# Deeper software pipeline for the expert tiles: work split between engines, PSUM bank plan, scatter order and weight prefetch order

A Trainium2 kernel in raw Bass, reviewed for correctness before it was run.

## The reference

~~~python
import numpy as np
import jax
import jax.numpy as jnp
def _softmax(x, axis=-1):
    return jax.nn.softmax(x, axis=axis)
def _gelu(x):
    return jax.nn.gelu(x, approximate=True)
def _silu(x):
    return jax.nn.silu(x)
def _sigmoid(x):
    return jax.nn.sigmoid(x)
def _layernorm(x, axis=-1, eps=1e-05):
    m = jnp.mean(x, axis=axis, keepdims=True)
    v = jnp.var(x, axis=axis, keepdims=True)
    return (x - m) / jnp.sqrt(v + eps)
def _scatter_add(tgt, idx, src, axis=0):
    return tgt.at[idx].add(src)
def _segment_sum(src, seg, n):
    return jax.ops.segment_sum(src, seg, n)
kernel_name = 'mk_macaron_d1_jaxref_r8_f661d2'
def setup_inputs(seed: int=0):
    np.random.seed(seed)
    _w = jnp.asarray
    def _L0_attn_setup():
        import jax, jax.numpy as jnp
        import numpy as np
        W_SEG = 256
        R = 4
        H = 16
        key = jax.random.key(seed)
        k0, k1, k2 = jax.random.split(key, 3)
        B, S, Hid = (2, 1024, 128)
        X = jax.random.normal(k0, (B, S, Hid), dtype=jnp.float32)
        Wq = jax.random.normal(k1, (Hid, Hid), dtype=jnp.float32) * 0.02
        bq = jnp.zeros((Hid,), jnp.float32)
        Wkv = jax.random.normal(k2, (Hid, 2 * Hid), dtype=jnp.float32) * 0.02
        bkv = jnp.zeros((2 * Hid,), jnp.float32)
        return {'X': X, 'Wq': Wq, 'bq': bq, 'Wkv': Wkv, 'bkv': bkv}
    _L0_attn_in = _L0_attn_setup()
    def _L0_ffn_setup():
        import jax, jax.numpy as jnp
        import numpy as np
        B, S, D, H, E = (4, 256, 128, 512, 8)
        key = jax.random.key(seed)
        ks = jax.random.split(key, 8)
        s_d = 1.0 / np.sqrt(D)
        s_h = 1.0 / np.sqrt(H)
        return {'x': jax.random.normal(ks[0], (B, S, D), dtype=jnp.float32), 'gate_w': jax.random.uniform(ks[1], (E, D), jnp.float32, -s_d, s_d), 'gate_b': jax.random.uniform(ks[2], (E,), jnp.float32, -s_d, s_d), 'w1': jax.random.uniform(ks[3], (E, H, D), jnp.float32, -s_d, s_d), 'b1': jax.random.uniform(ks[4], (E, H), jnp.float32, -s_d, s_d), 'w2': jax.random.uniform(ks[5], (E, D, H), jnp.float32, -s_h, s_h), 'b2': jax.random.uniform(ks[6], (E, D), jnp.float32, -s_h, s_h)}
    _L0_ffn_in = _L0_ffn_setup()
    _d = {'L0_attn_X': _L0_attn_in['X'], 'L0_attn_Wq': _L0_attn_in['Wq'], 'L0_attn_bq': _L0_attn_in['bq'], 'L0_attn_Wkv': _L0_attn_in['Wkv'], 'L0_attn_bkv': _L0_attn_in['bkv'], 'L0_ffn_gate_w': _L0_ffn_in['gate_w'], 'L0_ffn_gate_b': _L0_ffn_in['gate_b'], 'L0_ffn_w1': _L0_ffn_in['w1'], 'L0_ffn_b1': _L0_ffn_in['b1'], 'L0_ffn_w2': _L0_ffn_in['w2'], 'L0_ffn_b2': _L0_ffn_in['b2']}
    _x0 = _d['L0_attn_X']
    _d['L0_attn_X'] = jax.random.normal(jax.random.fold_in(jax.random.key(seed), 1), (32, 256, 128), dtype=_x0.dtype)
    del _x0
    return _d
def reference(L0_attn_X, L0_attn_Wq, L0_attn_bq, L0_attn_Wkv, L0_attn_bkv, L0_ffn_gate_w, L0_ffn_gate_b, L0_ffn_w1, L0_ffn_b1, L0_ffn_w2, L0_ffn_b2):
    def _L0_attn_ref(X, Wq, bq, Wkv, bkv):
        import jax, jax.numpy as jnp
        import numpy as np
        W_SEG = 256
        R = 4
        H = 16
        B, S, Hid = X.shape
        D = Hid // H
        num_points = W_SEG // R
        num_seg = S // W_SEG
        scale = 1.0 / np.sqrt(D).astype(np.float32)
        q = (X @ Wq + bq).reshape(B, S, H, D)
        kv = (X @ Wkv + bkv).reshape(B, S, 2, H, D)
        k, v = (kv[:, :, 0], kv[:, :, 1])
        base = (jnp.arange(num_seg)[:, None] * W_SEG + jnp.arange(num_points)[None, :] * R).reshape(-1)
        shift = jnp.arange(H) % R
        idx = base[None, :] + shift[:, None]
        Tq = idx.shape[1]
        idxT = idx.T
        head_ix = jnp.arange(H)[None, :]
        sq = q[:, idxT, head_ix, :]
        sk = k[:, idxT, head_ix, :]
        sv = v[:, idxT, head_ix, :]
        sq = sq.reshape(B, num_seg, num_points, H, D)
        sk = sk.reshape(B, num_seg, num_points, H, D)
        sv = sv.reshape(B, num_seg, num_points, H, D)
        scores = jnp.einsum('bsqhd,bskhd->bshqk', sq, sk) * scale
        probs = jax.nn.softmax(scores, axis=-1)
        ctx = jnp.einsum('bshqk,bskhd->bsqhd', probs, sv)
        ctx = ctx.reshape(B, Tq, H, D)
        out = jnp.zeros((B, S, H, D), ctx.dtype).at[:, idxT, head_ix, :].set(ctx)
        return out.reshape(B, S, Hid)
    def _L0_ffn_ref(x, gate_w, gate_b, w1, b1, w2, b2):
        import jax, jax.numpy as jnp
        import numpy as np
        B, S, D, H, E = (4, 256, 128, 512, 8)
        b, s, d = x.shape
        xf = x.reshape(-1, d)
        logits = xf @ gate_w.T + gate_b
        top1 = jnp.argmax(logits, axis=-1)
        out = jnp.zeros_like(xf)
        n_experts = w1.shape[0]
        for e in range(n_experts):
            h = jax.nn.relu(xf @ w1[e].T + b1[e])
            y = h @ w2[e].T + b2[e]
            out = out + jnp.where((top1 == e)[:, None], y, jnp.zeros((), y.dtype))
        return out.reshape(b, s, d)
    x = L0_attn_X
    x = x + 0.5 * _L0_ffn_ref(_layernorm(x, axis=-1), L0_ffn_gate_w, L0_ffn_gate_b, L0_ffn_w1, L0_ffn_b1, L0_ffn_w2, L0_ffn_b2)
    x = x + _L0_attn_ref(_layernorm(x, axis=-1), L0_attn_Wq, L0_attn_bq, L0_attn_Wkv, L0_attn_bkv)
    x = x + 0.5 * _L0_ffn_ref(_layernorm(x, axis=-1), L0_ffn_gate_w, L0_ffn_gate_b, L0_ffn_w1, L0_ffn_b1, L0_ffn_w2, L0_ffn_b2)
    return x
_drawn_inputs = setup_inputs
def setup_inputs(seed=0):
    import zlib
    import numpy as np
    out = dict(_drawn_inputs(seed))
    spreads = {'L0_attn_bq': (0.0, 0.8), 'L0_attn_bkv': (0.0, 0.1)}
    factors = {'L0_attn_Wq': 8.0, 'L0_attn_Wkv': 2.919}
    for name, (base, spread) in spreads.items():
        noise = np.random.default_rng([zlib.crc32(name.encode()), seed]).standard_normal(out[name].shape)
        drawn = base * np.exp(spread * noise) if base else spread * noise
        out[name] = jnp.asarray(drawn.astype(out[name].dtype))
    for name, factor in factors.items():
        out[name] = (out[name] * factor).astype(out[name].dtype)
    return out
~~~

## The kernel before

This version passed the check below.

Parts that the change does not touch are left out, as marked.

~~~python
from contextlib import ExitStack
import numpy as np
import concourse.bass as bass
from concourse import mybir
ALU = mybir.AluOpType
ACT = mybir.ActivationFunctionType
AX = mybir.AxisListType
ENGINE = mybir.EngineType
F32 = mybir.dt.float32
BF16 = mybir.dt.bfloat16
I32 = mybir.dt.int32
U32 = mybir.dt.uint32
P = 128
HEADS, HEAD_DIM, R = 16, 8, 4
CLASS_HEADS = HEADS // R
CLASS_CH = CLASS_HEADS * HEAD_DIM
ROWS = CLASS_HEADS // 2
PAIR = 2 * (HEAD_DIM + 1)
TOKENS_MAX = 8192
REGION = TOKENS_MAX // P + 1
SLOTS_MAX = 40
C_IDENT, C_TRI, C_IOTA, C_LOWER, C_HEAD, C_SLOT, C_REGION, C_EXPERT, C_END = (
# ... lines 23 to 36 left out
def macaron_kernel(nc, x, w_qkv, b_qkv, gate_w, gate_b, w1, b1, w2, b2, consts, out):
    TOKENS, D = x.shape
    E = gate_w.shape[1]
    HID = w1.shape[2]
    HC = HID // P
    CHUNKS = TOKENS // (P * R)
    TILES = TOKENS // P
# ... lines 44 to 47 left out
    LAST = 3
    QUAD, QUADS = 4, 10
    RING = QUAD * QUADS
    WORK = TILES + E - 1
    SLOTS = -(-WORK // QUAD) * QUAD
    spans = {}
    for f in range(2):
        at = 0
        for g in range(1, LAST + 1):
# ... lines 57 to 59 left out
            at = end
    list_no = {k: i for i, k in enumerate(spans)}
    def table_slots(k):
        return -(-spans[k][1] // QUAD) * QUAD - spans[k][0]
    W = D + 8
    C_MEAN, C_RSTD, C_TOKEN = D, D + 1, D + 7
    STATS = 6
    OUT_W = D + STATS
    NOBODY = 1 << 20
    PACK = HID + HC + D
    WEIGHT_SLOTS = 6
    HC_ACT = 3
    SEQ = P // 2
    EPS = 1e-5
    SCALE = float(1.0 / np.sqrt(HEAD_DIM))
    QKV = 3 * CLASS_CH
    QKVG = QKV + E
    TG_MAX = max(chunks for _, chunks in groups.values()) * R
    sorted_rows = nc.dram_tensor("sorted_rows", ((1 + E * REGION) * P, W), F32, kind="Internal").ap()
    sorted_tiles = sorted_rows.rearrange("(n p) w -> n p w", p=P)
    x1 = nc.dram_tensor("x1", (TOKENS, OUT_W), F32, kind="Internal").ap()
# ... lines 81 to 86 left out
    TN_MAX = max(norms.values()) * R
    STEPS = range(-3, CHUNKS + 2)
    stream = [("ffn0", c) for c in range(CHUNKS)]
    for j in STEPS:
        stream += [("attn", j + 3)] * (j + 3 < CHUNKS)
    stream_no = {step: n for n, step in enumerate(stream)}
    def stream_bank(n):
        return n % 2 if stream[n][0] == "ffn0" else 0
    pool_order = []
    for f in range(2):
        early = [("rows", (f, g), t) for g in range(LAST) for t in range(groups[f, g][1] * R)]
        final = [("rows", (f, LAST), t) for t in range(groups[f, LAST][1] * R)]
        outs = [("out", f, i) for i in range(WORK)]
        ahead = (0, 12)[f]
        pool_order += early + outs[:ahead]
        for row, tile in zip(final, outs[ahead:ahead + len(final)]):
            pool_order += [row, tile]
        pool_order += outs[ahead + len(final):]
    pool_no = {item: q for q, item in enumerate(pool_order)}
    RANK_TILE = 14
    def number(f, i):
        return f * WORK + i
    def ring(f, i):
        return (f * SLOTS + i) % RING
    def quad_of(f, i):
        return (f * SLOTS + i) // QUAD % QUADS
    def quad_count(f, i):
        q = (f * SLOTS + i) // QUAD
        return sum(min(QUAD, WORK - (m * QUAD) % SLOTS) for m in range(q % QUADS, q + 1, QUADS))
    def ring_before(f, i):
        s = f * SLOTS + i + QUAD - 1 - RING
        if s < 0:
            return None
        return (s // SLOTS, min(s % SLOTS, WORK - 1))
    with ExitStack() as ctx:
        def sb(name, shape, dt=F32):
            return ctx.enter_context(nc.sbuf_tensor(name, shape, dt))
        def sem(name):
            return ctx.enter_context(nc.semaphore(name))
        bank = [ctx.enter_context(nc.psum_tensor(f"bank{i}", [P, 512], F32)) for i in range(2)]
        classes = ctx.enter_context(nc.psum_tensor("classes", [P, R, 512], F32))
        bank += [classes[:, r, :] for r in range(R)]
        bank += [ctx.enter_context(nc.psum_tensor(f"bank{i}", [P, 512], F32)) for i in range(6, 8)]
# ... lines 130 to 192 left out
        tile_of = [sb(f"tile_of{f}", [P, SLOTS], I32) for f in range(2)]
        expert_of = [sb(f"expert_of{f}", [P, SLOTS], I32) for f in range(2)]
        pad_row = [sb(f"pad_row{f}", [P, E], I32) for f in range(2)]
        tile_rows = sb("tile_rows", [P, RING, W])
        tile_no = tile_rows[:].bitcast(U32)[:, :, C_TOKEN:C_TOKEN + 1]
        y_rows = sb("y_rows", [P, RING, OUT_W])
        stage_w = sb("stage_w", [P, WEIGHT_SLOTS, PACK])
        x_stage = sb("x_stage", [P, 2, D])
        xT = sb("xT", [P, 2, P])
        hT = sb("hT", [P, 2, HC, P])
        residual = sb("residual", [P, 2, D])
        V_SLOTS = 3
        qkv = sb("qkv", [P, R, QKV])
        qk = sb("qk", [P, 2, R, CLASS_CH])
        q_T = sb("q_T", [P, P])
        k_by_head = sb("k_by_head", [P, CLASS_HEADS, P])
        v_pairs = sb("v_pairs", [P, V_SLOTS, R, ROWS, 2, PAIR])
# ... lines 210 to 213 left out
        attended = sb("attended", [P, 2, R * CLASS_HEADS, HEAD_DIM])
        consts_loaded, weights_loaded = sem("consts_loaded"), sem("weights_loaded")
        x_loaded = [sem(f"x_loaded{c}") for c in range(CHUNKS)]
        pack_loaded, w2_loaded = sem("pack_loaded"), sem("w2_loaded")
# ... lines 218 to 222 left out
        fillers_made, fillers_stored = sem("fillers_made"), sem("fillers_stored")
        blocks_cleared = sem("blocks_cleared")
        v_done = sem("v_done")
        var_ready, std_ready, rstd_ready = sem("var_ready"), sem("std_ready"), sem("rstd_ready")
        xc_done, xc_copied = sem("xc_done"), sem("xc_copied")
        logits_done, logits_taken = sem("logits_done"), sem("logits_taken")
        onehot_ready, ranks_done = sem("onehot_ready"), sem("ranks_done")
        routed, tabled = sem("routed"), sem("tabled")
        landed = [sem(f"landed{s}") for s in range(2)]
        pads_stored = sem("pads_stored")
        rows_loaded = [sem(f"rows_loaded{q}") for q in range(QUADS)]
        w_staged = [sem(f"w_staged{w}") for w in range(WEIGHT_SLOTS)]
        x_staged, xT_done, xT_copied = sem("x_staged"), sem("xT_done"), sem("xT_copied")
        h_a_done, h_v_done, relu_a, relu_v = sem("h_a_done"), sem("h_v_done"), sem("relu_a"), sem("relu_v")
        y_done, residual_ready, y_ready = sem("y_done"), sem("residual_ready"), sem("y_ready")
        y_summed = sem("y_summed")
        qkv_done, qkv_scaled, qk_ready, v_ready = sem("qkv_done"), sem("qkv_scaled"), sem("qk_ready"), sem("v_ready")
        qkT_done, q_ready, k_ready = sem("qkT_done"), sem("q_ready"), sem("k_ready")
        scores_done, shifted, exp_done = sem("scores_done"), sem("shifted"), sem("exp_done")
        probsT_done, probsT_copied = sem("probsT_done"), sem("probsT_copied")
        ctx_done, ctx_used, x2_ready = sem("ctx_done"), sem("ctx_used"), sem("x2_ready")
        block = ctx.enter_context(nc.Block())
        def logits_bank(k):
            return bank[2 + k[1] % 2] if k[0] == 0 else bank[3][:, 256:512]
        def ranks_of(k):
            n = (groups[k][1] * R + 1) * E
            if k[0] == 0:
                return bank[6 + k[1] % 2][:, 0:n]
            if k[1] == LAST:
                return bank[7][:, 0:n]
            return bank[4][:, 256:256 + n]
        def wait_landed(eng, q):
            for m in (q - 1, q):
                if m >= 0:
                    eng.wait_ge(landed[m % 2], 16 * (m // 2 + 1))
        def load4(eng, which, table, i, top):
            _, values = nc.values_load_multi_w_load_instructions(
                table[0:1, i:i + QUAD], engines=(which,), min_val=0, max_val=top,
                skip_runtime_bounds_check_because="list_tiles makes them, within the tables for any routing")
            return values
        @block.sync
        def _(sp):
            for c in range(CHUNKS):
                sp.dma_start(x_sb[:, c * R:(c + 1) * R, 0:D], x_chunks[:, c]).then_inc(x_loaded[c], 16)
            sp.dma_start(w_pack[:, :, 0:HID], w1).then_inc(pack_loaded, 16)
            sp.dma_start(w_pack[:, :, HID:HID + HC], b1.rearrange("p (e c) -> p e c", c=HC)).then_inc(pack_loaded, 16)
            sp.dma_start(w_pack[:, :, HID + HC:PACK], b2.partition_broadcast(P)).then_inc(pack_loaded, 16)
            sp.dma_start(w2_sb[:], w2).then_inc(w2_loaded, 16)
            for r in range(R):
                for h in range(CLASS_HEADS):
                    row, channel = r * CLASS_CH + h * HEAD_DIM, (h * R + r) * HEAD_DIM
                    sp.dma_start(gate_rows[row:row + HEAD_DIM, :],
                                 gate_w[channel:channel + HEAD_DIM, :]).then_inc(gate_rows_loaded, 16)
            sp.wait_ge(fillers_made, 2)
            sp.dma_start(sorted_tiles[0], filler[:]).then_inc(fillers_stored, 16)
            sp.wait_ge(fillers_stored, 16)
            sp.wait_ge(pack_loaded, 48)
            def load_rows(f, i, n):
                before_these = ring_before(f, i)
                if before_these:
                    wait_landed(sp, pool_no["out", *before_these])
                at = load4(sp, ENGINE.SP, tile_of[f], i, E * REGION)
                for j in range(n):
                    s = ring(f, i + j)
                    sp.dma_start(tile_rows[:, s:s + 1, :],
                                 sorted_tiles[bass.ds(at[j], 1)].rearrange("n p w -> p n w")
                                 ).then_inc(rows_loaded[quad_of(f, i)], 16)
            def stage_weights(f, i, n):
                expert = load4(sp, ENGINE.SP, expert_of[f], i, E - 1)
                for j in range(n):
                    m = number(f, i + j)
                    if m >= WEIGHT_SLOTS:
                        freed = m - WEIGHT_SLOTS + 1
                        sp.wait_ge(h_v_done, freed)
                        sp.wait_ge(relu_a, freed)
                        sp.wait_ge(relu_v, freed)
                        sp.wait_ge(residual_ready, freed)
                    w = m % WEIGHT_SLOTS
                    sp.dma_start(stage_w[:, w:w + 1, :],
                                 w_pack[:, bass.ds(expert[j], 1), :]).then_inc(w_staged[w], 16)
            def store_pads(f):
                sp.wait_ge(tabled, list_no[f, LAST] + 1)
                for i in range(0, E, QUAD):
                    at = load4(sp, ENGINE.SP, pad_row[f], i, (1 + (E - 1) * REGION) * P + TOKENS)
                    for j in range(QUAD):
                        sp.dma_start(sorted_rows[bass.ds(at[j], P), :], filler[:]).then_inc(pads_stored, 16)
            for f in range(2):
                for g in range(1, LAST + 1):
                    lo, hi = spans[f, g]
                    quads = [(i, min(QUAD, hi - i)) for i in range(lo, hi, QUAD)]
                    sp.wait_ge(tabled, list_no[f, g] + 1)
                    stage_weights(f, *quads[0])
                    wait_landed(sp, pool_no["rows", (f, g), groups[f, g][1] * R - 1])
                    if g == LAST:
                        sp.wait_ge(pads_stored, 16 * E * (f + 1))
                    load_rows(f, *quads[0])
                    for q in range(1, len(quads) + 1):
                        if q < len(quads):
                            load_rows(f, *quads[q])
                        if q >= 2:
                            stage_weights(f, *quads[q - 1])
                        if g == LAST - 1 and q == len(quads):
                            store_pads(f)
                if f == 0:
                    wait_landed(sp, pool_no["out", 0, WORK - 1])
                    for c in range(CHUNKS):
                        sp.dma_start(x_sb[:, c * R:(c + 1) * R, 0:OUT_W], x1_chunks[:, c]).then_inc(x_loaded[c], 16)
            wait_landed(sp, pool_no["out", 1, WORK - 1])
        @block.gpsimd
        def _(pool):
# ... lines 333 to 340 left out
            nc.gpsimd.memset(v_pairs[:], 0.0).then_inc(blocks_cleared, 1)
            pool.wait_ge(blocks_cleared, 2)
            for h in range(2):
                s = slice(h * SEQ, (h + 1) * SEQ)
                at = h * (HEAD_DIM + 1) + HEAD_DIM
                for slot in range(V_SLOTS):
                    columns = v_pairs[s, slot, :, :, :, at:at + 1].rearrange("p r w b o -> p r (w b o)")
                    nc.gpsimd.memset(columns, 1.0).then_inc(blocks_cleared, 1)
            pool.wait_ge(blocks_cleared, 2 + 2 * V_SLOTS)
            pool.wait_ge(numbered, 2)
            for q, item in enumerate(pool_order):
                if item[0] == "rows":
                    _, k, t = item
                    if t == 0:
                        pool.wait_ge(routed, phase_no[k] + 1)
                    if q >= 2:
                        pool.wait_ge(landed[q % 2], 16 * (q // 2))
                    pool.indirect_dma_start(
                        out=sorted_rows, out_offset=bass.IndirectOffsetOnAxis(ap=rows[k][:, t:t + 1], axis=0),
                        in_=x_sb[:, groups[k][0] * R + t, :], in_offset=None).then_inc(landed[q % 2], 16)
                else:
                    _, f, i = item
                    s = ring(f, i)
                    pool.wait_ge(y_ready, number(f, i) + 1)
                    pool.wait_ge(landed[q % 2], 16 * (q // 2))
                    pool.indirect_dma_start(
                        out=(x1, out)[f], out_offset=bass.IndirectOffsetOnAxis(ap=tile_no[:, s, :], axis=0),
                        in_=y_rows[:, s, 0:(OUT_W, D)[f]], in_offset=None, bounds_check=TOKENS - 1,
                        oob_is_err=False).then_inc(landed[q % 2], 16)
        @block.scalar
        def _(act):
            act.dma_start(cst[:], consts).then_inc(consts_loaded, 16)
            act.dma_start(gate_sb[:], gate_w).then_inc(weights_loaded, 16)
            act.dma_start(gate_b_sb[:], gate_b.partition_broadcast(P)).then_inc(weights_loaded, 16)
            act.dma_start(wqkv_sb[:], w_qkv).then_inc(weights_loaded, 16)
            act.dma_start(bqkv_sb[:], b_qkv.partition_broadcast(P)).then_inc(weights_loaded, 16)
            def deviation(step):
                act.wait_ge(var_ready, norm_no[step] + 1)
                n = norms[step] * R
                nc.scalar.activation(std[:, 0:n], var[:, 0:n], ACT.Sqrt, bias=eps[:]).then_inc(std_ready, 1)
            def copy_chunk(use, c):
                n = stream_no[use, c]
                act.wait_ge(xc_done, n + 1)
                nc.scalar.activation(xc_T[:, n % 2, :, :], bank[stream_bank(n)][:, :], ACT.Copy).then_inc(xc_copied, 1)
            def experts(f, chores):
                def copy_xT(i):
                    n = number(f, i)
                    act.wait_ge(xT_done, n + 1)
                    nc.scalar.activation(xT[:, n % 2, :], bank[6][:, n % 2 * P:(n % 2 + 1) * P],
                                         ACT.Copy).then_inc(xT_copied, 1)
                def relu(i):
                    n = number(f, i)
                    act.wait_ge(h_a_done, n + 1)
                    for c in range(HC_ACT):
                        bias = stage_w[:, n % WEIGHT_SLOTS, HID + c:HID + c + 1]
                        last = nc.scalar.activation(hT[:, n % 2, c, :], bank[n % 2][:, c * P:(c + 1) * P], ACT.Relu,
                                                    bias=bias)
                    last.then_inc(relu_a, 1)
                copy_xT(0)
                for i in range(WORK):
                    relu(i)
                    if i + 1 < WORK:
                        copy_xT(i + 1)
                    if i in chores:
                        chores[i]()
            def attention_step(j):
                if 0 <= j + 2 < CHUNKS:
                    n = j + 2
                    act.wait_ge(qkv_done, n + 1)
                    if n >= 1:
                        act.wait_ge(v_ready, n)
                    if ("attn", n) in norms:
                        act.wait_ge(rstd_ready, norm_no["attn", n] + 1)
                    for r in range(R):
                        i = n * R + r
                        nc.scalar.activation(qkv[:, r, :], bank[1][:, r * QKVG:r * QKVG + QKV], ACT.Copy,
                                             scale=rstd_a[:, i:i + 1])
                    nc.scalar.activation(raw_x1[:, n * R:(n + 1) * R, :],
                                         bank[1][:, 0:R * QKVG].rearrange("p (r n) -> p r n", r=R)[:, :, QKV:QKVG],
                                         ACT.Copy).then_inc(qkv_scaled, 1)
                if j + 3 < CHUNKS:
                    copy_chunk("attn", j + 3)
                if 0 <= j < CHUNKS:
                    for s in range(2):
                        act.wait_ge(probsT_done, 2 * j + s + 1)
                        nc.scalar.activation(probsT[:, 4 * s:4 * s + 4, :], bank[6 + s][:, :],
                                             ACT.Copy).then_inc(probsT_copied, 1)
                if 0 <= j + 2 < CHUNKS:
                    act.wait_ge(qkT_done, j + 3)
                    nc.scalar.activation(q_T[:], bank[1][:, 0:P], ACT.Copy).then_inc(q_ready, 1)
                    for h in range(CLASS_HEADS):
                        last = nc.scalar.activation(k_by_head[:, h, :], bank[1][:, P:2 * P], ACT.Copy,
                                                    scale=head_mask[:, h:h + 1])
                    last.then_inc(k_ready, 1)
                if 0 <= j - 1 < CHUNKS:
                    act.wait_ge(att_T_done, j)
                    nc.scalar.activation(att_T[:], bank[0][:, 0:P], ACT.Copy).then_inc(att_T_copied, 1)
                if 0 <= j + 1 < CHUNKS:
                    for s in range(2):
                        act.wait_ge(shifted, 2 * (j + 1) + s + 1)
                        part = probs[:, (j + 1) % 2, 2 * s:2 * s + 2, :]
                        nc.scalar.activation(part, part, ACT.Exp, scale=SCALE).then_inc(exp_done, 1)
            act.wait_ge(eps_made, 1)
            for c in range(CHUNKS):
                copy_chunk("ffn0", c)
                for g, (at, chunks) in enumerate(groups[0, g] for g in range(LAST + 1)):
                    if c == min(at + chunks, CHUNKS - 1):
                        deviation(("ffn0", at))
            act.wait_ge(pack_loaded, 48)
            experts(0, {})
            act.wait_ge(blocks_cleared, 2 + 2 * V_SLOTS)
            copy_chunk("attn", 0)
            deviation(("attn", 0))
            for j in STEPS:
                if j > STEPS[0]:
# ... lines 456 to 464 left out
        def _(dve):
            count = [0]
            def done(ins):
                count[0] += 1
                return ins.then_inc(v_done, 1)
            def own():
                dve.wait_ge(v_done, count[0])
# ... lines 472 to 474 left out
            def centre():
                dve.wait_ge(means_done, 1)
                nc.vector.tensor_tensor(gate_c[:], gate_sb[:], bank[4][:, 0:E], ALU.subtract).then_inc(centred, 1)
                done(nc.vector.tensor_copy(gate_mean[:], bank[4][:, 0:E]))
                nc.vector.tensor_tensor(wqkv_c[:, :, 0:QKV], wqkv_sb[:],
                                        bank[5][:, 0:R * QKV].rearrange("p (r n) -> p r n", r=R),
                                        ALU.subtract).then_inc(centred, 1)
                dve.wait_ge(centred, 2)
                nc.vector.tensor_copy(wqkv_c[:, :, QKV:QKVG],
                                      gate_c[:].unsqueeze(1).to_broadcast([P, R, E])).then_inc(centred, 1)
            def gate_for_attention():
# ... lines 486 to 488 left out
                for r in range(R):
                    s = slice(r * CLASS_CH, (r + 1) * CLASS_CH)
                    nc.vector.tensor_tensor(gate_by_class[s, r, :], gate_rows[s, :], gate_mean[s, :],
                                            ALU.subtract).then_inc(gate_ready, 1)
            def moments(use, c):
                for i in range(c * R, (c + 1) * R):
                    done(nc.vector.bn_stats(stats[use][:, i, :], x_sb[:, i, 0:D]))
            def variance(step):
# ... lines 497 to 513 left out
                nc.vector.scalar_tensor_tensor(out=var[:, 0:n], in0=m2[:, 0:n], scalar=1.0 / D, in1=square[:, 0:n],
                                               op0=ALU.mult, op1=ALU.add).then_inc(var_ready, 1)
            def invert(step):
                use, at = step
# ... lines 518 to 590 left out
            def list_tiles(k):
# ... lines 592 to 640 left out
                if g != LAST:
                    done(nc.vector.tensor_tensor(next_tile[:], next_tile[:], used[:], ALU.add))
                own()
                dve.sem_inc(tabled, 1)
                yield
            def whole(steps):
                for _ in steps:
                    pass
            def experts(f, chores):
                def stage(i):
                    n, s = number(f, i), ring(f, i)
                    dve.wait_ge(rows_loaded[quad_of(f, i)], 16 * quad_count(f, i))
                    if n >= 2:
                        dve.wait_ge(xT_done, n - 1)
                    nc.vector.tensor_scalar(x_stage[:, n % 2, :], tile_rows[:, s, 0:D], tile_rows[:, s, C_MEAN:C_MEAN + 1],
                                            tile_rows[:, s, C_RSTD:C_RSTD + 1], ALU.subtract,
                                            ALU.mult).then_inc(x_staged, 1)
                def relu(i):
                    n = number(f, i)
                    dve.wait_ge(h_v_done, n + 1)
                    for c in range(HC_ACT, HC):
                        bias = stage_w[:, n % WEIGHT_SLOTS, HID + c:HID + c + 1]
                        last = nc.vector.tensor_scalar(hT[:, n % 2, c, :],
                                                       bank[2 + n % 2][:, (c - HC_ACT) * P:(c - HC_ACT + 1) * P],
                                                       bias, 0.0, ALU.add, ALU.max)
                    last.then_inc(relu_v, 1)
                def add_residual(i):
                    n, s = number(f, i), ring(f, i)
                    dve.wait_ge(w_staged[n % WEIGHT_SLOTS], 16 * (n // WEIGHT_SLOTS + 1))
                    nc.vector.scalar_tensor_tensor(
                        out=residual[:, n % 2, :], in0=stage_w[:, n % WEIGHT_SLOTS, HID + HC:PACK], scalar=0.5,
                        in1=tile_rows[:, s, 0:D], op0=ALU.mult, op1=ALU.add).then_inc(residual_ready, 1)
                def take_output(i):
                    n, s = number(f, i), ring(f, i)
                    dve.wait_ge(y_done, n + 1)
                    dve.wait_ge(residual_ready, n + 1)
                    summed = y_summed if f == 0 else y_ready
                    nc.vector.scalar_tensor_tensor(
                        out=y_rows[:, s, 0:D], in0=bank[4 + n % 2][:, 0:D], scalar=0.5, in1=residual[:, n % 2, :],
                        op0=ALU.mult, op1=ALU.add).then_inc(summed, 1)
                def take_moments(i):
                    n, s = number(f, i), ring(f, i)
                    dve.wait_ge(y_summed, n + 1)
                    nc.vector.bn_stats(y_rows[:, s, D:OUT_W], y_rows[:, s, 0:D]).then_inc(y_ready, 1)
                stage(0)
                stage(1)
                for i in range(WORK):
                    relu(i)
                    if i + 2 < WORK:
                        stage(i + 2)
                    if i >= 1:
                        take_output(i - 1)
                    if i >= 2:
                        dve.wait_ge(y_summed if f == 0 else y_ready, number(f, i - 1))
                    add_residual(i)
                    if f == 0 and i >= 1:
                        take_moments(i - 1)
                    for step in chores.get(i, ()):
                        next(step)
                take_output(WORK - 1)
                if f == 0:
                    take_moments(WORK - 1)
            def attention_step(j):
                if 0 <= j - 1 < CHUNKS:
                    n = j - 1
                    dve.wait_ge(ctx_done, n + 1)
                    if n >= 2:
                        dve.wait_ge(att_T_done, n - 1)
                    mine = attended[:, n % 2]
                    got = bank[6][:, 0:R * ROWS * PAIR].rearrange("p (w d) -> p w d", d=HEAD_DIM + 1)
                    done(nc.vector.reciprocal(inv_sum[:], got[:, :, HEAD_DIM]))
                    own()
                    nc.vector.tensor_tensor(mine, got[:, :, 0:HEAD_DIM],
                                            inv_sum[:].unsqueeze(2).to_broadcast([P, R * CLASS_HEADS, HEAD_DIM]),
                                            ALU.mult).then_inc(ctx_used, 1)
                    dve.wait_ge(ctx_used, n + 1)
                    chunk = x_sb[:, n * R:(n + 1) * R, :]
                    theirs = bass.AP(chunk.tensor, chunk.offset,
                                     [chunk.ap[0], [W + HEAD_DIM, R], [R * HEAD_DIM, CLASS_HEADS], [1, HEAD_DIM]])
                    nc.vector.tensor_tensor(theirs, theirs, mine.rearrange("p (r h) d -> p r h d", r=R),
                                            ALU.add).then_inc(x2_ready, 1)
                    dve.wait_ge(x2_ready, n + 1)
                    moments("ffn1", n)
# ... lines 724 to 733 left out
                def shift(s):
# ... lines 735 to 739 left out
                    nc.vector.tensor_tensor(
                        probs[:, n % 2, 2 * s:2 * s + 2, :].rearrange("p r (h q) -> p r h q", q=SEQ), sc,
                        m.unsqueeze(3).to_broadcast([P, 2, CLASS_HEADS, SEQ]), ALU.subtract).then_inc(shifted, 1)
                if 0 <= j + 1 < CHUNKS:
                    shift(0)
                if 0 <= j + 2 < CHUNKS:
                    n = j + 2
                    dve.wait_ge(qkv_scaled, n + 1)
                    nc.vector.tensor_tensor(qk[:].rearrange("p s r n -> p r s n"),
                                            qkv[:, :, 0:2 * CLASS_CH].rearrange("p r (s n) -> p r s n", s=2),
                                            bqkv_sb[:, :, 0:2 * CLASS_CH].rearrange("p r (s n) -> p r s n", s=2),
                                            ALU.add).then_inc(qk_ready, 1)
                if 0 <= j + 1 < CHUNKS:
                    shift(1)
# ... lines 754 to 794 left out
            variance(("ffn0", 12))
            whole(list_tiles((0, 2)))
            invert(("ffn0", 12))
            whole(pick((0, 3)))
            whole(place_rows((0, 3)))
            whole(list_tiles((0, 3)))
            dve.wait_ge(pack_loaded, 48)
            experts(0, {})
            for c in range(3):
                dve.wait_ge(x_loaded[c], 32)
            variance(("attn", 0))
            invert(("attn", 0))
            gate_for_attention()
# ... lines 808 to 840 left out
        def _(pe):
            def transpose_chunk(use, c):
                n = stream_no[use, c]
                pe.wait_ge(x_loaded[c], 16 if use == "ffn0" else 32)
                depth = 2 if use == "ffn0" else 1
                if n >= depth:
# ... lines 847 to 862 left out
            def gate_attended(c):
# ... lines 864 to 868 left out
                nc.tensor.matmul(logits_bank(k)[:, at:at + R * E], att_T[:],
                                 gate_by_class[:].rearrange("p r e -> p (r e)"), start=True,
                                 stop=True).then_inc(logits_done, 1)
            def rank(k):
                n = groups[k][1] * R
                at = ranks_of(k)
                pe.wait_ge(onehot_ready, phase_no[k] + 1)
                for t in range(n):
                    later = at[:, (t + 1) * E:(n + 1) * E].rearrange("p (t e) -> p t e", e=E)
                    last = nc.tensor.matmul(later, ones[:], onehot[:, t:t + 1, :].to_broadcast([P, n - t, E]),
                                            start=(t == 0), stop=(t == n - 1), skip_group_check=True)
                    if t == 0:
                        nc.tensor.matmul(at[:, 0:n * E], tri[:], onehot[:, 0:n].rearrange("p t e -> p (t e)"),
                                         start=False, stop=False, skip_group_check=True)
                last.then_inc(ranks_done, 1)
            def experts(f, chores):
                def transpose_x(i):
                    n = number(f, i)
                    pe.wait_ge(x_staged, n + 1)
                    nc.tensor.transpose(bank[6][:, n % 2 * P:(n % 2 + 1) * P], x_stage[:, n % 2, :],
                                        ident).then_inc(xT_done, 1)
                def hidden(i):
                    n = number(f, i)
                    w = n % WEIGHT_SLOTS
                    pe.wait_ge(w_staged[w], 16 * (n // WEIGHT_SLOTS + 1))
                    pe.wait_ge(xT_copied, n + 1)
                    for c in range(HC):
                        mine = bank[n % 2][:, c * P:(c + 1) * P]
                        if c >= HC_ACT:
                            mine = bank[2 + n % 2][:, (c - HC_ACT) * P:(c - HC_ACT + 1) * P]
                        last = nc.tensor.matmul(mine, stage_w[:, w, c * P:(c + 1) * P], xT[:, n % 2, :], start=True,
                                                stop=True)
                        if c == HC_ACT - 1:
                            last.then_inc(h_a_done, 1)
                    last.then_inc(h_v_done, 1)
                def output(i, expert):
                    n = number(f, i)
                    if n >= 2:
                        pe.wait_ge(y_ready, n - 1)
                    for c in range(HC):
                        if c in (0, HC_ACT):
                            pe.wait_ge(relu_a if c == 0 else relu_v, n + 1)
                        last = nc.tensor.matmul(bank[4 + n % 2][:, 0:D], hT[:, n % 2, c, :],
                                                w2_sb[:, bass.ds(expert, 1), c, :], start=(c == 0), stop=(c == HC - 1))
                    last.then_inc(y_done, 1)
                listed = {spans[k][0]: list_no[k] for k in spans if k[0] == f}
                transpose_x(0)
                for i in range(WORK):
                    hidden(i)
                    if i + 1 < WORK:
                        transpose_x(i + 1)
                    if i >= 1:
                        output(i - 1, of_quad[(i - 1) % QUAD])
                    if i % QUAD == 0:
                        if i in listed:
                            pe.wait_ge(tabled, listed[i] + 1)
                        of_quad = load4(pe, ENGINE.PE, expert_of[f], i, E - 1)
                    if i in chores:
                        chores[i]()
                output(WORK - 1, of_quad[(WORK - 1) % QUAD])
            def attention_step(j):
                if 0 <= j + 2 < CHUNKS:
                    n = j + 2
                    m = stream_no["attn", n]
                    pe.wait_ge(xc_copied, m + 1)
                    if n >= 1:
                        pe.wait_ge(q_ready, n)
                        pe.wait_ge(k_ready, n)
                    for r in range(R):
                        last = nc.tensor.matmul(bank[1][:, r * QKVG:(r + 1) * QKVG], xc_T[:, m % 2, r, :],
                                                wqkv_c[:, r, :], start=True, stop=True)
                    last.then_inc(qkv_done, 1)
                if 0 <= j - 2:
# ... lines 942 to 971 left out
                if 0 <= j - 1 < CHUNKS:
# ... lines 973 to 977 left out
                    nc.tensor.transpose(bank[0][:, 0:P], attended[:, c % 2].rearrange("p h d -> p (h d)"),
                                        ident).then_inc(att_T_done, 1)
                if 0 <= j + 2 < CHUNKS:
                    pe.wait_ge(qk_ready, j + 3)
# ... lines 982 to 1000 left out
            nc.tensor.matmul(bank[5][:, 0:R * QKV], average[:], wqkv_sb[:].rearrange("p r n -> p (r n)"), start=True,
                             stop=True).then_inc(means_done, 1)
            for c in range(CHUNKS + 1):
                if c < CHUNKS:
# ... lines 1005 to 1024 left out
def kernel(L0_attn_X, L0_attn_Wq, L0_attn_bq, L0_attn_Wkv, L0_attn_bkv, L0_ffn_gate_w, L0_ffn_gate_b,
# ... lines 1026 to 1048 left out
    for name, a in arrays.items():
        a = np.ascontiguousarray(a)
        maps[f"in_{name}"] = a
        args.append(nc.dram_tensor(f"in_{name}", a.shape, mybir.dt.from_np(a.dtype), kind="ExternalInput").ap())
    args.append(nc.dram_tensor("out_x", arrays["x"].shape, F32, kind="ExternalOutput").ap())
# ... lines 1054 to 1057 left out
~~~

## The change

The expert loop is re-pipelined so that TensorE runs two tiles ahead of its own second matmul. ScalarE now does every ReLU. VectorE takes over the copy of the transposed rows and keeps the residual and output work. Hidden activations rotate through three PSUM banks and transposes through two, with four staging slots for rows and three for residuals. The ranks of the last routing group move to the bank this frees, the final row scatters are issued as one run, and after the first span weights are staged behind the row loads.

~~~diff
--- before.py
+++ after.py
@@ -67,9 +67,11 @@
     OUT_W = D + STATS
     NOBODY = 1 << 20
     PACK = HID + HC + D
     WEIGHT_SLOTS = 6
-    HC_ACT = 3
+    AHEAD = 2
+    DEEP = 4
+    HIDDEN = 3
     SEQ = P // 2
     EPS = 1e-5
     SCALE = float(1.0 / np.sqrt(HEAD_DIM))
     QKV = 3 * CLASS_CH
@@ -96,15 +98,12 @@
     for f in range(2):
         early = [("rows", (f, g), t) for g in range(LAST) for t in range(groups[f, g][1] * R)]
         final = [("rows", (f, LAST), t) for t in range(groups[f, LAST][1] * R)]
         outs = [("out", f, i) for i in range(WORK)]
-        ahead = (0, 12)[f]
-        pool_order += early + outs[:ahead]
-        for row, tile in zip(final, outs[ahead:ahead + len(final)]):
-            pool_order += [row, tile]
-        pool_order += outs[ahead + len(final):]
+        ahead = (0, 14)[f]
+        pool_order += early + outs[:ahead] + final + outs[ahead:]
     pool_no = {item: q for q, item in enumerate(pool_order)}
-    RANK_TILE = 14
+    RANK_TILE = 12
     def number(f, i):
         return f * WORK + i
     def ring(f, i):
         return (f * SLOTS + i) % RING
@@ -196,12 +195,12 @@
         tile_rows = sb("tile_rows", [P, RING, W])
         tile_no = tile_rows[:].bitcast(U32)[:, :, C_TOKEN:C_TOKEN + 1]
         y_rows = sb("y_rows", [P, RING, OUT_W])
         stage_w = sb("stage_w", [P, WEIGHT_SLOTS, PACK])
-        x_stage = sb("x_stage", [P, 2, D])
-        xT = sb("xT", [P, 2, P])
-        hT = sb("hT", [P, 2, HC, P])
-        residual = sb("residual", [P, 2, D])
+        x_stage = sb("x_stage", [P, DEEP, D])
+        xT = sb("xT", [P, DEEP, P])
+        hT = sb("hT", [P, HIDDEN, HC, P])
+        residual = sb("residual", [P, 3, D])
         V_SLOTS = 3
         qkv = sb("qkv", [P, R, QKV])
         qk = sb("qk", [P, 2, R, CLASS_CH])
         q_T = sb("q_T", [P, P])
@@ -232,9 +231,9 @@
         pads_stored = sem("pads_stored")
         rows_loaded = [sem(f"rows_loaded{q}") for q in range(QUADS)]
         w_staged = [sem(f"w_staged{w}") for w in range(WEIGHT_SLOTS)]
         x_staged, xT_done, xT_copied = sem("x_staged"), sem("xT_done"), sem("xT_copied")
-        h_a_done, h_v_done, relu_a, relu_v = sem("h_a_done"), sem("h_v_done"), sem("relu_a"), sem("relu_v")
+        h_done, relu_done = sem("h_done"), sem("relu_done")
         y_done, residual_ready, y_ready = sem("y_done"), sem("residual_ready"), sem("y_ready")
         y_summed = sem("y_summed")
         qkv_done, qkv_scaled, qk_ready, v_ready = sem("qkv_done"), sem("qkv_scaled"), sem("qk_ready"), sem("v_ready")
         qkT_done, q_ready, k_ready = sem("qkT_done"), sem("q_ready"), sem("k_ready")
@@ -248,9 +247,9 @@
             n = (groups[k][1] * R + 1) * E
             if k[0] == 0:
                 return bank[6 + k[1] % 2][:, 0:n]
             if k[1] == LAST:
-                return bank[7][:, 0:n]
+                return bank[3][:, 0:n]
             return bank[4][:, 256:256 + n]
         def wait_landed(eng, q):
             for m in (q - 1, q):
                 if m >= 0:
@@ -292,11 +291,10 @@
                 for j in range(n):
                     m = number(f, i + j)
                     if m >= WEIGHT_SLOTS:
                         freed = m - WEIGHT_SLOTS + 1
-                        sp.wait_ge(h_v_done, freed)
-                        sp.wait_ge(relu_a, freed)
-                        sp.wait_ge(relu_v, freed)
+                        sp.wait_ge(h_done, freed)
+                        sp.wait_ge(relu_done, freed)
                         sp.wait_ge(residual_ready, freed)
                     w = m % WEIGHT_SLOTS
                     sp.dma_start(stage_w[:, w:w + 1, :],
                                  w_pack[:, bass.ds(expert[j], 1), :]).then_inc(w_staged[w], 16)
@@ -310,17 +308,18 @@
                 for g in range(1, LAST + 1):
                     lo, hi = spans[f, g]
                     quads = [(i, min(QUAD, hi - i)) for i in range(lo, hi, QUAD)]
                     sp.wait_ge(tabled, list_no[f, g] + 1)
-                    stage_weights(f, *quads[0])
+                    if g == 1:
+                        stage_weights(f, *quads[0])
                     wait_landed(sp, pool_no["rows", (f, g), groups[f, g][1] * R - 1])
                     if g == LAST:
                         sp.wait_ge(pads_stored, 16 * E * (f + 1))
                     load_rows(f, *quads[0])
                     for q in range(1, len(quads) + 1):
                         if q < len(quads):
                             load_rows(f, *quads[q])
-                        if q >= 2:
+                        if q >= 2 or g > 1:
                             stage_weights(f, *quads[q - 1])
                         if g == LAST - 1 and q == len(quads):
                             store_pads(f)
                 if f == 0:
@@ -360,9 +359,9 @@
                         in_=x_sb[:, groups[k][0] * R + t, :], in_offset=None).then_inc(landed[q % 2], 16)
                 else:
                     _, f, i = item
                     s = ring(f, i)
-                    pool.wait_ge(y_ready, number(f, i) + 1)
+                    pool.wait_ge(y_ready if f == 0 else y_summed, number(f, i) + 1)
                     pool.wait_ge(landed[q % 2], 16 * (q // 2))
                     pool.indirect_dma_start(
                         out=(x1, out)[f], out_offset=bass.IndirectOffsetOnAxis(ap=tile_no[:, s, :], axis=0),
                         in_=y_rows[:, s, 0:(OUT_W, D)[f]], in_offset=None, bounds_check=TOKENS - 1,
@@ -382,26 +381,18 @@
                 n = stream_no[use, c]
                 act.wait_ge(xc_done, n + 1)
                 nc.scalar.activation(xc_T[:, n % 2, :, :], bank[stream_bank(n)][:, :], ACT.Copy).then_inc(xc_copied, 1)
             def experts(f, chores):
-                def copy_xT(i):
-                    n = number(f, i)
-                    act.wait_ge(xT_done, n + 1)
-                    nc.scalar.activation(xT[:, n % 2, :], bank[6][:, n % 2 * P:(n % 2 + 1) * P],
-                                         ACT.Copy).then_inc(xT_copied, 1)
                 def relu(i):
                     n = number(f, i)
-                    act.wait_ge(h_a_done, n + 1)
-                    for c in range(HC_ACT):
-                        bias = stage_w[:, n % WEIGHT_SLOTS, HID + c:HID + c + 1]
-                        last = nc.scalar.activation(hT[:, n % 2, c, :], bank[n % 2][:, c * P:(c + 1) * P], ACT.Relu,
-                                                    bias=bias)
-                    last.then_inc(relu_a, 1)
-                copy_xT(0)
+                    act.wait_ge(h_done, n + 1)
+                    for c in range(HC):
+                        last = nc.scalar.activation(hT[:, n % HIDDEN, c, :], bank[n % HIDDEN][:, c * P:(c + 1) * P],
+                                                    ACT.Relu,
+                                                    bias=stage_w[:, n % WEIGHT_SLOTS, HID + c:HID + c + 1])
+                    last.then_inc(relu_done, 1)
                 for i in range(WORK):
                     relu(i)
-                    if i + 1 < WORK:
-                        copy_xT(i + 1)
                     if i in chores:
                         chores[i]()
             def attention_step(j):
                 if 0 <= j + 2 < CHUNKS:
@@ -445,9 +436,8 @@
                 copy_chunk("ffn0", c)
                 for g, (at, chunks) in enumerate(groups[0, g] for g in range(LAST + 1)):
                     if c == min(at + chunks, CHUNKS - 1):
                         deviation(("ffn0", at))
-            act.wait_ge(pack_loaded, 48)
             experts(0, {})
             act.wait_ge(blocks_cleared, 2 + 2 * V_SLOTS)
             copy_chunk("attn", 0)
             deviation(("attn", 0))
@@ -649,56 +639,54 @@
             def experts(f, chores):
                 def stage(i):
                     n, s = number(f, i), ring(f, i)
                     dve.wait_ge(rows_loaded[quad_of(f, i)], 16 * quad_count(f, i))
-                    if n >= 2:
-                        dve.wait_ge(xT_done, n - 1)
-                    nc.vector.tensor_scalar(x_stage[:, n % 2, :], tile_rows[:, s, 0:D], tile_rows[:, s, C_MEAN:C_MEAN + 1],
-                                            tile_rows[:, s, C_RSTD:C_RSTD + 1], ALU.subtract,
-                                            ALU.mult).then_inc(x_staged, 1)
-                def relu(i):
+                    if n >= DEEP:
+                        dve.wait_ge(xT_done, n + 1 - DEEP)
+                    nc.vector.tensor_scalar(x_stage[:, n % DEEP, :], tile_rows[:, s, 0:D],
+                                            tile_rows[:, s, C_MEAN:C_MEAN + 1], tile_rows[:, s, C_RSTD:C_RSTD + 1],
+                                            ALU.subtract, ALU.mult).then_inc(x_staged, 1)
+                def copy_xT(i):
                     n = number(f, i)
-                    dve.wait_ge(h_v_done, n + 1)
-                    for c in range(HC_ACT, HC):
-                        bias = stage_w[:, n % WEIGHT_SLOTS, HID + c:HID + c + 1]
-                        last = nc.vector.tensor_scalar(hT[:, n % 2, c, :],
-                                                       bank[2 + n % 2][:, (c - HC_ACT) * P:(c - HC_ACT + 1) * P],
-                                                       bias, 0.0, ALU.add, ALU.max)
-                    last.then_inc(relu_v, 1)
+                    dve.wait_ge(xT_done, n + 1)
+                    nc.vector.tensor_copy(xT[:, n % DEEP, :], bank[6 + n % 2][:, 0:P]).then_inc(xT_copied, 1)
                 def add_residual(i):
                     n, s = number(f, i), ring(f, i)
-                    dve.wait_ge(w_staged[n % WEIGHT_SLOTS], 16 * (n // WEIGHT_SLOTS + 1))
+                    w = n % WEIGHT_SLOTS
+                    dve.wait_ge(w_staged[w], 16 * (n // WEIGHT_SLOTS + 1))
+                    if n >= 3:
+                        dve.wait_ge(y_summed, n - 2)
                     nc.vector.scalar_tensor_tensor(
-                        out=residual[:, n % 2, :], in0=stage_w[:, n % WEIGHT_SLOTS, HID + HC:PACK], scalar=0.5,
+                        out=residual[:, n % 3, :], in0=stage_w[:, w, HID + HC:PACK], scalar=0.5,
                         in1=tile_rows[:, s, 0:D], op0=ALU.mult, op1=ALU.add).then_inc(residual_ready, 1)
                 def take_output(i):
                     n, s = number(f, i), ring(f, i)
                     dve.wait_ge(y_done, n + 1)
                     dve.wait_ge(residual_ready, n + 1)
-                    summed = y_summed if f == 0 else y_ready
                     nc.vector.scalar_tensor_tensor(
-                        out=y_rows[:, s, 0:D], in0=bank[4 + n % 2][:, 0:D], scalar=0.5, in1=residual[:, n % 2, :],
-                        op0=ALU.mult, op1=ALU.add).then_inc(summed, 1)
+                        out=y_rows[:, s, 0:D], in0=bank[4 + n % 2][:, 0:D], scalar=0.5, in1=residual[:, n % 3, :],
+                        op0=ALU.mult, op1=ALU.add).then_inc(y_summed, 1)
                 def take_moments(i):
                     n, s = number(f, i), ring(f, i)
                     dve.wait_ge(y_summed, n + 1)
                     nc.vector.bn_stats(y_rows[:, s, D:OUT_W], y_rows[:, s, 0:D]).then_inc(y_ready, 1)
-                stage(0)
-                stage(1)
-                for i in range(WORK):
-                    relu(i)
-                    if i + 2 < WORK:
-                        stage(i + 2)
-                    if i >= 1:
-                        take_output(i - 1)
-                    if i >= 2:
-                        dve.wait_ge(y_summed if f == 0 else y_ready, number(f, i - 1))
-                    add_residual(i)
-                    if f == 0 and i >= 1:
-                        take_moments(i - 1)
+                for i in range(DEEP):
+                    stage(i)
+                for i in range(AHEAD):
+                    copy_xT(i)
+                for i in range(WORK + AHEAD):
+                    if i + AHEAD < WORK:
+                        copy_xT(i + AHEAD)
+                    if i + DEEP < WORK:
+                        stage(i + DEEP)
+                    if i < WORK:
+                        add_residual(i)
+                    if i >= AHEAD:
+                        take_output(i - AHEAD)
+                    if f == 0 and i >= AHEAD + 1:
+                        take_moments(i - AHEAD - 1)
                     for step in chores.get(i, ()):
                         next(step)
-                take_output(WORK - 1)
                 if f == 0:
                     take_moments(WORK - 1)
             def attention_step(j):
                 if 0 <= j - 1 < CHUNKS:
@@ -797,9 +785,8 @@
             invert(("ffn0", 12))
             whole(pick((0, 3)))
             whole(place_rows((0, 3)))
             whole(list_tiles((0, 3)))
-            dve.wait_ge(pack_loaded, 48)
             experts(0, {})
             for c in range(3):
                 dve.wait_ge(x_loaded[c], 32)
             variance(("attn", 0))
@@ -884,49 +871,53 @@
             def experts(f, chores):
                 def transpose_x(i):
                     n = number(f, i)
                     pe.wait_ge(x_staged, n + 1)
-                    nc.tensor.transpose(bank[6][:, n % 2 * P:(n % 2 + 1) * P], x_stage[:, n % 2, :],
-                                        ident).then_inc(xT_done, 1)
+                    if n >= 2:
+                        pe.wait_ge(xT_copied, n - 1)
+                    nc.tensor.transpose(bank[6 + n % 2][:, 0:P], x_stage[:, n % DEEP, :], ident).then_inc(xT_done, 1)
                 def hidden(i):
                     n = number(f, i)
                     w = n % WEIGHT_SLOTS
                     pe.wait_ge(w_staged[w], 16 * (n // WEIGHT_SLOTS + 1))
                     pe.wait_ge(xT_copied, n + 1)
+                    if n >= HIDDEN:
+                        pe.wait_ge(relu_done, n + 1 - HIDDEN)
                     for c in range(HC):
-                        mine = bank[n % 2][:, c * P:(c + 1) * P]
-                        if c >= HC_ACT:
-                            mine = bank[2 + n % 2][:, (c - HC_ACT) * P:(c - HC_ACT + 1) * P]
-                        last = nc.tensor.matmul(mine, stage_w[:, w, c * P:(c + 1) * P], xT[:, n % 2, :], start=True,
+                        last = nc.tensor.matmul(bank[n % HIDDEN][:, c * P:(c + 1) * P],
+                                                stage_w[:, w, c * P:(c + 1) * P], xT[:, n % DEEP, :], start=True,
                                                 stop=True)
-                        if c == HC_ACT - 1:
-                            last.then_inc(h_a_done, 1)
-                    last.then_inc(h_v_done, 1)
-                def output(i, expert):
+                    last.then_inc(h_done, 1)
+                def output(i):
                     n = number(f, i)
                     if n >= 2:
-                        pe.wait_ge(y_ready, n - 1)
+                        pe.wait_ge(y_summed, n - 1)
+                    pe.wait_ge(relu_done, n + 1)
                     for c in range(HC):
-                        if c in (0, HC_ACT):
-                            pe.wait_ge(relu_a if c == 0 else relu_v, n + 1)
-                        last = nc.tensor.matmul(bank[4 + n % 2][:, 0:D], hT[:, n % 2, c, :],
-                                                w2_sb[:, bass.ds(expert, 1), c, :], start=(c == 0), stop=(c == HC - 1))
+                        last = nc.tensor.matmul(bank[4 + n % 2][:, 0:D], hT[:, n % HIDDEN, c, :],
+                                                w2_sb[:, bass.ds(expert[i], 1), c, :], start=(c == 0), stop=(c == HC - 1))
                     last.then_inc(y_done, 1)
                 listed = {spans[k][0]: list_no[k] for k in spans if k[0] == f}
-                transpose_x(0)
+                expert = {}
+                def load_experts(i):
+                    if i in listed:
+                        pe.wait_ge(tabled, listed[i] + 1)
+                    for j, value in enumerate(load4(pe, ENGINE.PE, expert_of[f], i, E - 1)):
+                        expert[i + j] = value
+                for i in range(AHEAD):
+                    transpose_x(i)
                 for i in range(WORK):
                     hidden(i)
-                    if i + 1 < WORK:
-                        transpose_x(i + 1)
-                    if i >= 1:
-                        output(i - 1, of_quad[(i - 1) % QUAD])
+                    if i + AHEAD < WORK:
+                        transpose_x(i + AHEAD)
+                    if i >= AHEAD:
+                        output(i - AHEAD)
                     if i % QUAD == 0:
-                        if i in listed:
-                            pe.wait_ge(tabled, listed[i] + 1)
-                        of_quad = load4(pe, ENGINE.PE, expert_of[f], i, E - 1)
+                        load_experts(i)
                     if i in chores:
                         chores[i]()
-                output(WORK - 1, of_quad[(WORK - 1) % QUAD])
+                for i in range(WORK - AHEAD, WORK):
+                    output(i)
             def attention_step(j):
                 if 0 <= j + 2 < CHUNKS:
                     n = j + 2
                     m = stream_no["attn", n]
~~~

## The check

The check is the build for the chip, then a run in the instruction-level simulator with its race detector on. The run must end, and the outputs must be finite and agree with the reference within bounds. The ways it can end:

A. it passes
B. a data race: two accesses to the same memory (SBUF, PSUM or DRAM) that nothing orders, a PSUM bank conflict among them
C. a semaphore race: a wait that different increments can meet, or an increment or clear that is not ordered with a wait and can change what the wait sees
D. deadlock or hang: instructions wait on each other for ever, whether the build finds the cycle, the simulator stops, or the run times out
E. NaN or inf turns up in an output or on the way
F. wrong values: finite, but they differ from the reference by more than the check allows
G. a read of memory that was never written or still holds another tile's data, or an access out of bounds
H. the build refuses the kernel: no space, an operand or instruction that the hardware rules do not allow, or a check of the builder such as low-precision accumulation
I. the chip stops the program with an error

## The review, before the run

Sizes: WORK = 71, SLOTS = 72, RING = 40, AHEAD = 2, DEEP = 4, HIDDEN = 3. Tile n counts on over both FFNs, 0 to 141.

**Hidden banks 0–2.** PE writes and ACT reads. `pe.wait_ge(relu_done, n + 1 - HIDDEN)` means relu(n-3) has finished with the bank. Safe. For f=1, n=71 starts in bank 2, which the attention scores have left.

**hT, three slots.** relu(n) overwrites what output(n-3) read. output(n-3) runs in PE trip n-1, before hidden(n), and relu(n) waits `h_done, n + 1`. PE completes matmuls in order. Safe.

**Transpose banks 6/7, x_stage, xT.**
- Transpose n waits `xT_copied, n - 1`, so copy n-2 is done.
- stage(n) waits `xT_done, n + 1 - DEEP`, so transpose n-4 is done.
- copy_xT(n) overwrites the xT slot of hidden(n-4). It waits for transpose n, which PE issues after hidden(n-2).
- All three are safe.

**Output banks 4/5 and residual.** output(n) waits `y_summed, n - 1`, so take_output(n-2) is done. add_residual(n) waits `y_summed, n - 2`, and take_output(n-3) ran one trip earlier, so VectorE does not wait on itself. y_summed now counts all 142 tiles and y_ready only the 71 of f=0. The pool wait selects between them to match.

**Moments.** In f=0, trips 3 to 72 take moments 0 to 69, and the tail takes 70. All are covered.

**Ranks in bank 3.** Hidden no longer writes bank 3. The last group's logits share the bank, and the first rank matmul clears its written-bits. However, `onehot_ready` comes after those logits were used, and clearing bits leaves data alone. In FFN 0, ranks in banks 6/7 and logits in banks 2/3 are consumed before stage(0) lets PE start.

**Weights.** With g = 1, quad 0 is staged first and quads 1 onward in the loop. With g > 1, all quads are staged in the loop. Each is staged once. Slot reuse waits for all three readers: `h_done`, `relu_done`, `residual_ready`. ACT needs no pack_loaded wait, because h_done follows PE's w_staged wait. VectorE waits on w_staged itself.

**SP against VectorE.** Staging tile m needs add_residual(m-6). That trip first needs stage(m-2), whose quad SP loaded before staging m. At a span boundary, the last tile hi-1 needs stage(hi-3), which is inside the loaded span. load_rows(i) waits for an output 37 slots back, so it does not close a cycle.

**Pool.** In f=0, final rows precede outputs, and VectorE has routed them before experts(0). In f=1, 14 outputs precede final rows. Row loads before slot 52 wait on no later output. The landed parity counts still hold one DMA per semaphore.

**Expert values.** output(3) runs in trip 5, after load_experts(4), so up to five loaded values are live on PE. This is fine if registers follow live ranges. The same helper already loads far more values over SP's program than can be live together. The dict holding every value is a small build risk.

**Least trust: RANK_TILE = 12.** PE blocks in rank at trip 12 after hidden(12), transpose_x(14) and output(10). VectorE can then finish trip 12, but trip 13 needs transpose 15. The last step of pick for (1, 3) must therefore fall at chore index 12 or earlier; index 13 would be a deadlock. The chore table is in the part left out. If it is derived from RANK_TILE, the allowed distance is the same as before. place_rows, blocked in trip d, allows rank up to trip d+2, which is looser than the old d+1. An ACT chore at a allows VectorE to reach a+2, against a+1 before.

**Space and numerics.** About 4.6 KB more per partition, which by a rough total fits. The semaphore count falls by two. The arithmetic is unchanged apart from which engine does ReLU.

A 75%, B 5%, C 2%, D 10%, E 1%, F 2%, G 1%, H 3%, I 1%.

Forecast: A.

## The result

The version passed the check. It also gave the right result on a Trainium2 chip.

## Why

Tile numbers n run over both FFNs, 0 to 141, with WORK = 71. What would break is worked out by hand and marked "not run".

**Transposes run two ahead, so they need two banks.** In PE's trip i, `transpose_x(i + AHEAD)` waits `pe.wait_ge(xT_copied, n - 1)`, which covers the copy of tile i. VectorE's copy of tile i+1 may still be reading. It reads `bank[6 + n % 2]`, the other bank. Two halves of bank 6, as before, would have let a PE write meet a VectorE read in one bank (not run). The PSUM page of the Trainium skill says this collides even at disjoint columns.

**The last ranks had to leave bank 7.** Odd transposes now write bank 7 during FFN 1, and the waits printed for them do not name VectorE's read of the ranks. `return bank[3][:, 0:n]` is free because hidden uses only `bank[n % HIDDEN]`, banks 0 to 2. Logits sit in columns 256 to 511 of bank 3.

**Residuals need three slots.** `add_residual(n)` waits `dve.wait_ge(y_summed, n - 2)`, met by take_output(n-3) one VectorE trip earlier. With two slots the slot's last reader is take_output(n-2). It stands after add_residual(n) in the same trip, so a correct wait would hold VectorE for ever (not run).

**The weight order had to change with the staging depth.** Let lo be the first tile of a span with g > 1.
- In SP's code, `load_rows(f, *quads[0])` stands after the place where the old code staged that quad's weights.
- Staging tile lo+2 waits on add_residual(lo-4).
- In VectorE's trip lo-4, `stage(i + DEEP)` is stage(lo) and stands before that add_residual. It waits for the rows of lo.
- With the old order, SP would wait for VectorE's residual, and VectorE for SP's later row load (not run).

The line `if g == 1:` and the test `if q >= 2 or g > 1:` remove this cycle. Each quad is still staged once. Staging tile m now needs stage(m-2), whose rows SP has already loaded.

**Counters.** take_output now always raises y_summed, so y_ready stops at 71. Pool picks the right one with `y_ready if f == 0 else y_summed`, and PE waits on y_summed. Either wait left on y_ready would hang in FFN 1: Pool's first output there needs 72 (not run). Moments cover tiles 0 to 69 in trips 3 to 72, and the tail takes 70.

**Hidden activations.** relu(n) overwrites hT that output(n-3) read. PE issues output(n-3) in trip n-1, before hidden(n), and ScalarE waits `act.wait_ge(h_done, n + 1)`. The bank is covered by `pe.wait_ge(relu_done, n + 1 - HIDDEN)`.

**The dropped pack_loaded waits.** SP still waits for 48 before staging. PE and VectorE wait on w_staged, and ScalarE follows PE through h_done.

**Chores.** The use of RANK_TILE is in a part left out; taken as PE's chore index, PE's rank at trip 12 needs pick complete by VectorE's trip 12, because trip 13 copies transpose 15, which stands after the rank in PE's order. Staging a span's first rows now falls in trip lo-4 instead of lo-2. So the span's table must be done by trip lo-5, two trips earlier than before. RANK_TILE moved earlier by the same two.

The pass shows the chore table and span starts fit these limits. It does not show how much slack is left, nor how registers are assigned to the `expert` values, nor whether the version is faster.

## On a chip

A simulator pass fixes one set of timings, while on the chip overlaps can differ. The PSUM page of the Trainium skill says that accesses by two engines to one bank and quadrant at the same time raise an error status and can leave wrong or lost data, so bank use must be safe at any timing. It also says that written-bits persist from earlier kernels, so they cannot be assumed clear. Here the version also gave the right result on a Trainium2 chip; how many runs that covers is not stated.

## The review in hindsight

The forecast was right. Three steps decided it: counting each ring against the waits (three hidden banks, two transpose banks, three residual slots), seeing that y_ready stops at 71 and that Pool selects the counter to match, and working out that staging tile m needs stage(m-2), "whose quad SP loaded before staging m".

There is one real gap. At its least trusted place the review bounded RANK_TILE by pick and place_rows only. It did not count that staging four ahead moves the deadline for a span's table and first rows from trip lo-3 to lo-5. The lines `stage(i + DEEP)` and SP's `tabled` wait give that number, and it fits the two-trip move of RANK_TILE. The review checked the new weight order, which was enough for the forecast; that the old order would now deadlock is added under Why. The gap did not change the result.

## What to carry to other kernels

When a software pipeline is made deeper, recount every buffer and PSUM bank against the new distance between writer and last reader, and give each overlapping pair of engines separate banks. Then recount the deadlines: a producer that runs in another engine's program, such as a row load or a table, may now be needed trips earlier than its place in code order allows. Where a semaphore is split or its meaning moves, check every waiter's highest value against the total number of increments.
